# A change to a kernel

A Trainium2 kernel in raw Bass. Each change is traced through the code before it is run; then its result is given, and at the end why.

## The inputs

From the reference program:

~~~python
kernel_name = 'mk_prb_d1_jaxref_r4_0c5936'
_drawn_inputs = setup_inputs
def setup_inputs(seed: int=0):
    np.random.seed(seed)
    _w = jnp.asarray
    def _L0_attn_setup():
        import jax, jax.numpy as jnp
        import numpy as np
        HIDDEN = 512
        KEY = 512
        EPS = 1e-05
        key = jax.random.key(seed)
        k1, k2, k3 = jax.random.split(key, 3)
        B, S = (4, 512)
        x = jax.random.normal(k1, (B, S, HIDDEN), dtype=jnp.float32)
        bq = 1.0 / np.sqrt(HIDDEN)
        qkv = jax.random.uniform(k2, (HIDDEN, KEY * 3), minval=-bq, maxval=bq, dtype=jnp.float32)
        bo = 1.0 / np.sqrt(KEY)
        o_proj = jax.random.uniform(k3, (KEY, HIDDEN), minval=-bo, maxval=bo, dtype=jnp.float32)
        gamma = jnp.ones((HIDDEN,), dtype=jnp.float32)
        beta = jnp.zeros((HIDDEN,), dtype=jnp.float32)
        return {'x': x, 'qkv': qkv, 'o_proj': o_proj, 'gamma': gamma, 'beta': beta}
    _L0_attn_in = _L0_attn_setup()
    def _L0_ffn_setup():
        import jax, jax.numpy as jnp
        import numpy as np
        def _sparsify_2to4(h):
            B, S, I = h.shape
            g = h.reshape(B, S, I // 4, 4)
            a = jnp.abs(g)
            _, idx = jax.lax.top_k(a, 2)
            pos = jnp.arange(4)
            mask = (pos == idx[..., 0:1]) | (pos == idx[..., 1:2])
            return (g * mask.astype(g.dtype)).reshape(B, S, I)
        key = jax.random.key(seed)
        k1, k2, k3, k4 = jax.random.split(key, 4)
        B, S, H, I = (4, 512, 512, 2048)
        x = jax.random.normal(k1, (B, S, H), dtype=jnp.float32)
        w_gate = jax.random.normal(k2, (H, I), dtype=jnp.float32) / np.sqrt(H)
        w_up = jax.random.normal(k3, (H, I), dtype=jnp.float32) / np.sqrt(H)
        w_down = jax.random.normal(k4, (I, H), dtype=jnp.float32) / np.sqrt(I)
        return {'x': x, 'w_gate': w_gate, 'w_up': w_up, 'w_down': w_down}
    _L0_ffn_in = _L0_ffn_setup()
    _d = {'L0_attn_x': _L0_attn_in['x'], 'L0_attn_qkv': _L0_attn_in['qkv'], 'L0_attn_o_proj': _L0_attn_in['o_proj'], 'L0_attn_gamma': _L0_attn_in['gamma'], 'L0_attn_beta': _L0_attn_in['beta'], 'L0_ffn_w_gate': _L0_ffn_in['w_gate'], 'L0_ffn_w_up': _L0_ffn_in['w_up'], 'L0_ffn_w_down': _L0_ffn_in['w_down']}
    _x0 = _d['L0_attn_x']
    _d['L0_attn_x'] = jax.random.normal(jax.random.fold_in(jax.random.key(seed), 1), (1, 2048, 512), dtype=_x0.dtype)
    del _x0
    return _d
def setup_inputs(seed=0):
    import zlib
    import numpy as np
    out = dict(_drawn_inputs(seed))
    spreads = {'L0_attn_gamma': (1.0, 0.6), 'L0_attn_beta': (0.0, 0.526)}
    factors = {'L0_attn_qkv': 3.124, 'L0_attn_o_proj': 2.993}
    for name, (base, spread) in spreads.items():
        noise = np.random.default_rng([zlib.crc32(name.encode()), seed]).standard_normal(out[name].shape)
        drawn = base * np.exp(spread * noise) if base else spread * noise
        out[name] = jnp.asarray(drawn.astype(out[name].dtype))
    for name, factor in factors.items():
        out[name] = (out[name] * factor).astype(out[name].dtype)
    return out
~~~

## The kernel

This version passes the check below. Parts that the changes do not touch are left out, as marked.

~~~python
import concourse.bass as bass
from concourse import mybir
from contextlib import ExitStack
ALU = mybir.AluOpType
ACT = mybir.ActivationFunctionType
AX = mybir.AxisListType
F32 = mybir.dt.float32
F32R = mybir.dt.float32r
BF16 = mybir.dt.bfloat16
P = 128
W = 512
EPS = 1e-5
MASKED = -3.0e38
A11, A12, A22, S3, S1, S2, S4 = range(7)
B11, B21, B22, T1, T2, T3, T4 = range(7)
NOP = 7
def attention_ffn(nc, x, x_t, qkv_t, o_proj, gamma, beta, w_units, w_down, out):
    _, S, D = x.shape
    KT = D // P
    NT = S // P
    NCH = S // W
    TC = W // P
    G = 4
# ... lines 24 to 33 left out
    row_stats_dram = nc.dram_tensor("row_stats", (NCH, 4, TC, P), F32, kind="Internal").ap()
    xn_dram = nc.dram_tensor("xn_t", (NCH, KT, P, W), F32, kind="Internal").ap()
    resid_dram = nc.dram_tensor("resid", (NT, P, D), F32, kind="Internal").ap()
# ... lines 37 to 42 stand in the diff
    xh, z, v = ([fills(kind, c) for c in range(NCH)] for kind in ("xh", "z", "v"))
    x_stats, x_rstd, x_scale, row_turn, xw_load, row_store, row_spread, xt_load, xn_store = (
        [(kind, c, 0) for c in range(NCH)] for kind in ("x_stats", "x_rstd", "x_scale", "row_turn", "xw_load", "row_store",
                                                        "row_spread", "xt_load", "xn_store"))
    stat = [fills("stat", c) for c in range(NCH)]
    xh_pre, xn = ([fills(kind, c)[0:2] for c in range(NCH)] for kind in ("xh_pre", "xn"))
    exp = [("exp", n, 0) for n in range(NT)]
# ... lines 50 to 78 stand in the diff
            steps.append(("rows_store", i - 1, 0))
        steps += between.get(i, [])
        if i + 1 < NT:
# ... lines 82 to 94 left out
    for kind, n, k in steps:
        if kind == "row_turn":
            turn_no[kind, n] = len(turn_no)
        elif kind in ("head", "attend"):
# ... lines 99 to 104 left out
        elif kind in ("qk_weight", "vo_weight", "z", "v"):
# ... lines 106 to 108 left out
    with ExitStack() as ctx:
        def sem(name):
            return ctx.enter_context(nc.semaphore(name))
        KB = 1024
        base = (nc.sbuf_base + 31) // 32 * 32
        def at(name, offset, shape, dt):
            return nc.alloc_sbuf_tensor_at(name, shape, dt, offset=base + offset)
        bank = [ctx.enter_context(nc.psum_tensor(f"bank{b}", [P, W], F32)) for b in range(8)]
# ... lines 117 to 120 left out
        xt_raw = [[at(f"xt_raw{c}_{h}", o * KB, [P, 2, W], F32) for h, o in enumerate(pair)]
                  for c, pair in enumerate(((112, 116), (16, 20), (80, 84), (120, 124)))]
# ... lines 123 to 132 left out
        xw = [at(f"xw{i}", o * KB, [P, TC, D], F32) for i, o in enumerate((80, 120))]
        rows_wide = at("rows_wide", 88 * KB, [P, 4, TC, P], F32)
        spread = [at("spread0", 48 * KB, [P, 2, W], F32)] + [at(f"spread{c}", o * KB, [P, 4, W], F32) for c, o in ((1, 24), (2, 56), (3, 88))]
# ... lines 136 to 157 stand in the diff
        def small(name, cols, dt=F32):
            o = small_end[0]
# ... lines 160 to 176 left out
        turned = [(xT_hi[2], xT_lo[2]), (xT_hi[3], xT_lo[3]), (v_hi[1], v_lo[1]), (v_hi[0], v_lo[0])]
        affine_loaded = sem("affine_loaded")
        xw_loaded, xt_loaded = [sem("xw0_loaded"), sem("xw1_loaded")], [sem(f"xt_loaded{c}") for c in range(NCH)]
        row_stat_stored, spread_loaded = sem("row_stat_stored"), sem("spread_loaded")
        xn_stored = [sem(f"xn_stored{c}") for c in range(NCH)]
# ... lines 182 to 188 stand in the diff
        stats_ready, rstd_ready, rstd2_ready, scale_ready = sem("stats_ready"), sem("rstd_ready"), sem("rstd2_ready"), sem("scale_ready")
        rows_wide_ready, rows_turned, rows_kept = sem("rows_wide_ready"), sem("rows_turned"), sem("rows_kept")
        xh_scaled, xh_affine, xh_hi_ready, xh_ready = (sem(n) for n in ("xh_scaled", "xh_affine", "xh_hi_ready", "xh_ready"))
        xn_scaled, xn_ready = sem("xn_scaled"), [sem(f"xn_ready{c}") for c in range(NCH)]
        turn_full, turn_hi, turn_free = sem("turn_full"), sem("turn_hi"), sem("turn_free")
        prod_full, prod_hi, prod_free = sem("prod_full"), sem("prod_hi"), sem("prod_free")
        vec_step = sem("vec_step")
# ... lines 196 to 201 stand in the diff
        acc_loaded, out_stored = sem("acc_loaded"), sem("out_stored")
        full = [sem("gate_full"), sem("up_full")]
        kept = [sem("gate_kept"), sem("up_kept")]
        summed = [sem("gate_summed"), sem("up_summed")]
        silu_ready, hid_ready, mag_ready = sem("silu_ready"), sem("hid_ready"), sem("mag_ready")
        pick_step, picked, hs_hi_ready, hs_ready = sem("pick_step"), sem("picked"), sem("hs_hi_ready"), sem("hs_ready")
        down_full, added = sem("down_full"), sem("added")
        PICK = 11
        X_ORDER = (B11, B21, T2, T3, T1, B22, T4)
        F_P1, F_P2, F_P6, F_P7, F_P5, F_P3, F_P4, FILLS = 1, 2, 3, 4, 5, 6, 7, 7
# ... lines 212 to 225 stand in the diff
        def a_tile(n, r):
            return hid_a[(2 * n + r) % 6]
        def b_tile(n, r):
            return hid_b[(2 * n + r) % 8]
# ... lines 230 to 233 left out
        def dw_at(j):
            return dw if j < ND // 2 - 1 else dw_last
        def dw_raw_at(j):
            return dw_raw if j < ND // 2 - 1 else dw_last_raw
# ... lines 238 to 245 left out
        def a_free(n):
            return G * (2 * ((n - 3) // 2) + 1) if n >= 3 else 0
# ... lines 248 to 250 left out
        def _(sp):
# ... lines 252 to 260 left out
            def load_xt(c):
                for h in range(2):
                    sp.dma_start(xt_raw[c][h][:], xt_chunks[c][:, 2 * h:2 * h + 2, :]).then_inc(xt_loaded[c], 16)
            load_xt(0)
            sp.dma_start(xw[1][:], x_chunks[1]).then_inc(xw_loaded[1], 16)
            for n in range(2):
# ... lines 267 to 273 stand in the diff
                for h in range(2):
                    sp.dma_start(dw_raw_at(j)[:, h, 1, :, :], down_units[j % NJ, h]).then_inc(dw_loaded[h], 16)
# ... lines 276 to 302 left out
            load_X(0, B11, 0, 0)
            load_X(0, T3, 0, 1)
# ... lines 305 to 310 stand in the diff
            sp.wait_ge(resid_stored, 16 * NT)
            load_down(0)
            sp.dma_start(acc[:], resid_dram[0:2 * TC].rearrange("t p d -> p t d")).then_inc(acc_loaded, 16)
            for n in range(N_Q + 2):
                d = n - 2
                if n == NQ - 1:
# ... lines 317 to 320 left out
                    sp.wait_ge(full[1], FILLS * n + F_P7)
                    load_X(1, T3, 0, 3)
                    sp.wait_ge(full[1], FILLS * n + F_P3)
                    load_X(1, B22, 2, 3)
# ... lines 325 to 334 stand in the diff
                if d >= 0 and d % NQ >= NQ - 2:
                    for t in range(TC):
# ... lines 337 to 344 left out
        def _(pool):
# ... lines 346 to 353 left out
            done = 3
            def small_step(ins):
                nonlocal done
# ... lines 357 to 382 stand in the diff
                    pool.wait_ge(stats_ready, n + 1)
                    var, rstd = mean_var[:, own, 1], row_stat[:, n, 0, :, 0]
                    small_step(nc.gpsimd.tensor_scalar(var_eps[:, own], var, EPS, None, ALU.add))
                    nc.gpsimd.tensor_tensor(rstd, var_eps[:, own], neg_half[:], ALU.pow).then_inc(rstd_ready, 1)
                    pool.wait_ge(rstd_ready, n + 1)
                    small_step(nc.gpsimd.tensor_tensor(scaled_var[:, own], var, rstd, ALU.mult))
# ... lines 389 to 422 stand in the diff
                for n, ((l_hi, l_lo), (r_hi, r_lo)) in enumerate(pairs):
                    pe.matmul(dst, l_hi, r_hi, start=(n == 0 and flags.get("first", True)), stop=False)
                    pe.matmul(dst, l_hi, r_lo, start=False, stop=False)
                    last = pe.matmul(dst, l_lo, r_hi, start=False, stop=(n == len(pairs) - 1 and flags.get("last", True)))
# ... lines 427 to 466 left out
            for kind, n, k in steps:
                if kind in ("qk_weight", "vo_weight"):
                    left, right = (0, 1) if kind == "qk_weight" else (2, 3)
                    if k == 1:
                        continue
                    together = (0, 1) if k == 0 else (k,)
# ... lines 473 to 480 stand in the diff
                            if q == KT - 1:
                                last.then_inc(prod_full, 1)
                elif kind == "row_turn":
# ... lines 484 to 530 left out
            def block_product(m, n, w_op, x_op, dst, first):
                for kt in range(2):
                    u = wset[n % 2][:, 2 * m + kt, :, w_op, :]
                    x_hi, x_lo = X_hi[x_op][:, kt, :], X_lo[x_op][:, kt, :]
                    pe.matmul(dst[:], u[:, 0, :], x_hi, start=(first and kt == 0), stop=False, skip_group_check=True)
                    pe.matmul(dst[:], u[:, 0, :], x_lo, start=False, stop=False, skip_group_check=True)
                    last = pe.matmul(dst[:], u[:, 1, :], x_hi, start=False, stop=(kt == 1), skip_group_check=True)
                last.then_inc(full[m], 1)
            def gate_up(n):
                X, Y, Z = bank[0:2], bank[2:4], bank[4:6]
                new_X = n % NQ == 0
                def X_wait(i):
# ... lines 543 to 569 stand in the diff
                    pe.wait_ge(kept[m], 3 * n + 2)
                    block_product(m, n, S1, T1, X[m], False)
                X_wait(5)
                for m in range(2):
                    pe.wait_ge(kept[m], 3 * n + 3)
# ... lines 575 to 581 stand in the diff
                if i < ND - 3 or (i == ND - 3 and t < 2):
# ... lines 583 to 596 stand in the diff
                for t in range(TC):
# ... lines 598 to 618 left out
        def _(act):
# ... lines 620 to 624 left out
            def probs_hi(n, g):
# ... lines 626 to 628 left out
                    act.wait_ge(group_attended, gno - PT_RING + 1)
# ... lines 630 to 636 stand in the diff
            def down_hi(j):
                for h in range(2):
                    act.wait_ge(dw_loaded[h], 16 * (j + 1))
                    nc.scalar.copy(dw_at(j)[:, h, 0, :, :], dw_raw_at(j)[:, h, 1, :, :]).then_inc(dw_hi, 1)
            def X_halves(p, some):
                for i in some:
                    o = X_ORDER[i]
                    if o in (B11, B21, B22):
                        act.wait_ge(X_loaded[o], 16 * (p + 1))
                    else:
                        act.wait_ge(X_summed, 4 * p + {T1: 1, T2: 2, T4: 3, T3: 4}[o])
                    if p:
                        act.wait_ge(full[1], FILLS * (NQ - 1) + i + 1)
                    nc.scalar.copy(X_hi[o][:], X_raw[o][:]).then_inc(X_hi_ready, 1)
            affines = 0
            exp_done = set()
            for kind, n, k in steps:
# ... lines 654 to 690 left out
                elif kind == "head":
# ... lines 692 to 698 stand in the diff
                        if g == HEAD and n + 1 < NT and n + 1 not in exp_done:
                            exp_done.add(n + 1)
                            exponentials(n + 1)
                elif kind == "exp":
# ... lines 703 to 709 stand in the diff
                    act.wait_ge(hid_ready, wait_hid)
                if wait_hs:
                    act.wait_ge(hs_ready, wait_hs)
                nc.scalar.copy(dst[:], src[:]).then_inc(kept[m], 1)
            def magnitude(i, r):
                nc.scalar.activation(mag_at(i)[:, r, :], unit_of(down_half[i], r)[:], ACT.Abs).then_inc(mag_ready, 1)
            def kept_hi(i):
                for r in range(G):
# ... lines 718 to 724 stand in the diff
                if i >= 0:
                    act.wait_ge(down_full, TC * i)
                    for r in range(G):
# ... lines 728 to 755 stand in the diff
                    act.wait_ge(hid_ready, 4 * (n - 1) + 3)
# ... lines 757 to 768 stand in the diff
            magnitude(ND - 2, 1)
            act.wait_ge(hid_ready, 4 * (N_Q - 1) + 2)
            magnitude(ND - 2, 3)
# ... lines 772 to 782 left out
        def _(dve):
            made = [0]
            def step(ins):
                made[0] += 1
                ins.then_inc(vec_step, 1)
                return made[0]
            def probs_lo(n, g):
                no = turn_no["probs", n, g]
                width, slot = len(key_tiles(n)[g]) * P, group_no[n, g] % PT_RING
# ... lines 792 to 797 stand in the diff
                o = X_ORDER[i]
                dve.wait_ge(X_hi_ready, NOP * p + i + 1)
                nc.vector.tensor_tensor(X_lo[o][:], X_raw[o][:], X_hi[o][:].bitcast(F32), ALU.subtract).then_inc(X_ready, 1)
            def X_first(p):
                dve.wait_ge(X_loaded[B11], 16 * (p + 1))
                dve.wait_ge(X_loaded[3], 16 * (p + 1))
                if p:
                    dve.wait_ge(full[1], FILLS * (NQ - 1) + F_P5)
                X_sum(p, T1, T3, B11)
            def X_second(p):
                dve.wait_ge(X_loaded[B22], 16 * (p + 1))
                dve.wait_ge(X_summed, 4 * p + 1)
                X_sum(p, T2, B22, T1)
            def X_third(p):
                dve.wait_ge(X_loaded[B21], 16 * (p + 1))
                dve.wait_ge(X_summed, 4 * p + 2)
                if p:
                    dve.wait_ge(full[1], FILLS * (NQ - 1) + F_P4)
                X_sum(p, T4, B21, T2)
# ... lines 817 to 823 stand in the diff
                elif kind == "stat":
# ... lines 825 to 851 left out
                elif kind == "xh_pre":
# ... lines 853 to 857 left out
                    if n >= 2 and k == 0:
                        dve.wait_ge(xn_ready[0 if n == 2 else 2], 2)
                    part = xh_raw[n][:, 2 * k:2 * k + 2, :]
# ... lines 861 to 866 stand in the diff
                    if n >= 2:
# ... lines 868 to 882 left out
                elif kind == "scores":
# ... lines 884 to 900 left out
                    done = step(nc.vector.reduce_max(part_max[:, slot, parts:parts + 1], diagonal, AX.X))
                    dve.wait_ge(vec_step, done)
                    done = step(nc.vector.reduce_max(row_max[:, slot:slot + 1], part_max[:, slot, 0:parts + 1], AX.X))
                    dve.wait_ge(vec_step, done)
                    nc.vector.tensor_scalar(neg_max[:, slot:slot + 1], row_max[:, slot:slot + 1], -SCALE, None,
                                            ALU.mult).then_inc(max_ready, 1)
                elif kind == "head":
# ... lines 908 to 919 stand in the diff
                        probs_lo(n, g)
                    dve.wait_ge(rows_loaded[slot], 16 * (n // 2 + 1))
# ... lines 922 to 928 stand in the diff
                    dve.wait_ge(group_attended, group_no[n, len(key_tiles(n)) - 1] + 1)
                    nc.vector.scalar_tensor_tensor(out=rows[:, slot, :], in0=o_bank[:], scalar=inv_sum[:, n:n + 1],
                                                   in1=rows[:, slot, :], op0=ALU.mult, op1=ALU.add).then_inc(rows_ready, 1)
            def add_sum(m, n, src, fill, dst, snaps):
# ... lines 933 to 942 stand in the diff
                tile = (d % 2) * TC + t
                if i % NQ < 2 and t == 0:
                    dve.wait_ge(acc_loaded, 16 * (i // NQ + 1))
                if i == ND - 2:
                    dve.wait_ge(added, no - TC + 1)
                dve.wait_ge(down_full, no + 1)
                nc.vector.tensor_tensor(acc[:, tile, :], down_bank(i, t)[:], acc[:, tile, :], ALU.add).then_inc(added, 1)
# ... lines 950 to 976 left out
            def kept_lo(i, r):
                dve.wait_ge(hs_hi_ready, G * i + r + 1)
                nc.vector.tensor_tensor(hs_lo_at(i)[r][:], unit_of(down_half[i], r)[:], hs_hi_at(i)[:, r, :].bitcast(F32),
                                        ALU.subtract).then_inc(hs_ready, 1)
# ... lines 981 to 1009 stand in the diff
                dve.wait_ge(full[1], FILLS * n + F_P3)
                dve.wait_ge(silu_ready, 4 * n + 3)
                if b_free(n):
                    dve.wait_ge(hs_ready, b_free(n))
                if n == 1:
                    dve.wait_ge(resid_stored, 16 * NT)
# ... lines 1016 to 1021 stand in the diff
                    X_second(1)
                    X_third(1)
                    add_down(i, 1)
# ... lines 1025 to 1027 left out
                    add_down(i, 2)
                    X_lo_half(1, 1)
                    X_lo_half(1, 2)
# ... lines 1031 to 1036 stand in the diff
            i = ND - 3
            first_beats(i + 1)
# ... lines 1039 to 1090 left out
        args.append(nc.dram_tensor(name, a.shape, mybir.dt.from_np(a.dtype), kind="ExternalInput").ap())
# ... lines 1092 to 1095 left out
~~~

## The check

Each version is built for the chip and then run in the instruction-level simulator with its race detector on. The run must end, and the outputs must be finite and agree with the reference within bounds. A version can fail by a data race, a semaphore race, a deadlock, NaN or inf, wrong values, a read of memory that it has not written, or a refusal by the build. The simulator fills memory that was never written with NaN and refuses most reads of bytes that still belong to an earlier tile.

## Change 1, to the kernel above

~~~diff
--- before.py
+++ after.py
@@ -37,6 +37,7 @@
     NQ = 2 * NJ
     N_Q = 2 * NQ
     ND = N_Q
+    wop_dram = nc.dram_tensor("w_operands", (NQ, P, 4 * 2 * NOP * P), F32, kind="Internal").ap()
     def fills(kind, n):
         return [(kind, n, k) for k in range(KT)]
     qk, vo = fills("qk_weight", 0), fills("vo_weight", 0)
@@ -50,29 +51,28 @@
     split = [fills("split", m) for m in range(4)]
     steps = [step for k in range(KT) for step in (split[0][k], split[1][k])]
     steps += [*stat[0], x_stats[0], x_rstd[0], qk[0], qk[1], split[2][0], split[3][0], qk[2], split[2][1], split[3][1], qk[3],
-              xw_load[2], xt_load[1], split[2][2], split[3][2], split[2][3], split[3][3], x_scale[0], ("x_rows", 0, 0), vo[0], vo[1],
-              ("x_turn", 0, 0), *xh_pre[0], vo[2], xh[0][0], stat[1][0], xh[0][1], stat[1][1], vo[3], xh[0][2], stat[1][2], xh[0][3],
-              stat[1][3], x_stats[1], x_rstd[1], *xn[0], xw_load[3], *z[0][0:2], x_scale[1], z[0][2], row_turn[1], row_store[1], z[0][3],
-              ("scores", 0, 0), row_spread[1], exp[0], v[0][0], *stat[2][0:2]]
+              xw_load[2], xt_load[1], split[2][2], split[3][2], x_scale[0], ("x_rows", 0, 0), split[2][3], split[3][3],
+              ("x_turn", 0, 0), vo[0], vo[1], *xh_pre[0], vo[2], xh[0][0], stat[1][0], xh[0][1], stat[1][1], vo[3], xh[0][2], stat[1][2],
+              xh[0][3], stat[1][3], x_stats[1], x_rstd[1], xw_load[3], *z[0][0:2], x_scale[1], z[0][2], row_turn[1], row_store[1],
+              z[0][3], row_spread[1], ("scores", 0, 0), exp[0], v[0][0], xn[0][0], v[0][1], xn[0][1], xn_store[0]]
     before = {3: [z[1][0]]}
-    between = {3: [z[1][1], row_turn[2], row_store[2], *z[1][2:4], row_spread[2]],
-               7: z[2],
-               11: z[3]}
-    beside = {0: [v[0][1], *stat[2][2:4], x_stats[2], x_rstd[2], xt_load[2]],
-              1: [xh_pre[1][0], v[0][2], xh_pre[1][1]],
-              2: [*xh[1], v[0][3], x_scale[2], xn_store[0]],
-              3: [*xn[1], stat[3][0], stat[3][1]],
-              4: [v[1][0], stat[3][2], stat[3][3], x_stats[3], x_rstd[3], xt_load[3]],
-              5: [v[1][1], *xh_pre[2], x_scale[3], xn_store[1]],
-              6: [v[1][2], row_turn[3], row_store[3], *xh[2], row_spread[3]],
-              7: [v[1][3], *xn[2]],
-              8: [xn_store[2], v[2][0]],
-              9: [v[2][1], *xh_pre[3]],
-              10: [v[2][2], *xh[3], *xn[3]],
-              11: [v[2][3], xn_store[3]],
-              12: [*v[3], ("w_load", 0, 0)],
-              13: [("w_sum", 0, 0), ("w_sum", 0, 1), ("w_hi", 0, 0), ("w_hi", 0, 1), ("w_lo", 0, 0), ("w_lo", 0, 1)],
-              14: [("w_hi", 0, 2), ("w_hi", 0, 3), ("w_lo", 0, 2), ("w_lo", 0, 3)]}
+    between = {3: [z[1][1], x_scale[2], *z[1][2:4], v[1][0]],
+               7: [*z[2], v[2][0]],
+               11: [*z[3], v[3][0]]}
+    beside = {0: [v[0][2], xh_pre[1][0]],
+              1: [xh_pre[1][1], v[0][3], *xh[1][0:2]],
+              2: [*xh[1][2:4], *stat[2], x_stats[2], x_rstd[2], xt_load[2]],
+              3: [v[1][1], *stat[3], x_stats[3], x_rstd[3], xt_load[3]],
+              4: [v[1][2], row_turn[2], row_store[2], *xn[1], row_spread[2], xn_store[1], x_scale[3]],
+              5: [v[1][3], *xh_pre[2]],
+              6: [row_turn[3], row_store[3], *xh[2], row_spread[3], *xn[2], xn_store[2]],
+              8: [v[2][1]],
+              9: [v[2][2], *xh_pre[3]],
+              10: [v[2][3], *xh[3], *xn[3], xn_store[3]],
+              11: [v[3][1]],
+              12: [*v[3][2:4], ("w_load", 0, 0)],
+              13: [("w_sum", 0, 0), *fills("w_hi", 0)],
+              14: fills("w_lo", 0)}
     for i in range(NT):
         steps += [*before.get(i, []), ("head", i, 0)]
         if i >= 1:
@@ -136,22 +136,23 @@
         X_hi = [at(f"X_hi{o}", 8 * o * KB, [P, 2, W], F32R) for o in range(NOP)]
         X_lo = [at(f"X_lo{o}", (8 * o + 4) * KB, [P, 2, W], F32R) for o in range(NOP)]
         X_raw = [at(f"X_raw{o}", (8 * o + 4) * KB, [P, 2, W], F32) for o in range(NOP)]
-        beats_a, beats_b = at("beats_a", 56 * KB, [P, 2, W], BF16), at("beats_b", 58 * KB, [P, 2, W], BF16)
-        beats_c, pair_sum = at("beats_c", 60 * KB, [P, 2, W], BF16), at("pair_sum", 62 * KB, [P, 2, W], BF16)
+        beats_a, beats_b = at("beats_a", 160 * KB, [P, 2, W], BF16), at("beats_b", 162 * KB, [P, 2, W], BF16)
+        beats_c, pair_sum = at("beats_c", 164 * KB, [P, 2, W], BF16), at("pair_sum", 166 * KB, [P, 2, W], BF16)
         wset = [at("wset0", 128 * KB, [P, 4, 2, NOP, P], F32R), at("wset1", 64 * KB, [P, 4, 2, NOP, P], F32R)]
         wsum = [at("wsum0", 128 * KB, [P, 4, 2, NOP, P], F32), at("wsum1", 64 * KB, [P, 4, 2, NOP, P], F32)]
-        wsum_early = [at(f"wsum_early{m}", o * KB, [P, 2, NOP, P], F32) for m, o in enumerate((56, 168))]
+        wsum_early = at("wsum_early", 160 * KB, [P, 4, NOP, P], F32)
         acc = at("acc", 96 * KB, [P, 2 * TC, D], F32)
         dw = at("dw", 112 * KB, [P, 2, 2, 2, D], F32R)
-        dw_last = at("dw_last", 0, [P, 2, 2, 2, D], F32R)
-        dw_raw, dw_last_raw = at("dw_raw", 112 * KB, [P, 2, 2, 2, D], F32), at("dw_last_raw", 0, [P, 2, 2, 2, D], F32)
-        g_sum = [at(f"g_sum{i}", (160 + 2 * i) * KB, [P, W], F32) for i in range(4)]
+        dw_last = at("dw_last", 128 * KB, [P, 2, 2, 2, D], F32R)
+        dw_raw, dw_last_raw = at("dw_raw", 112 * KB, [P, 2, 2, 2, D], F32), at("dw_last_raw", 128 * KB, [P, 2, 2, 2, D], F32)
+        g_sum = [at(f"g_sum{i}", (56 + 2 * i) * KB, [P, W], F32) for i in range(4)]
         mag = at("mag", 168 * KB, [P, G, W], F32)
         hs_hi = at("hs_hi", 168 * KB, [P, G, W], F32R)
         hs_lo = [at(f"hs_lo{r}", o * KB, [P, W], F32R) for r, o in enumerate((156, 158, 92, 94))]
-        last_mag = [at(f"last_mag{i}", o * KB, [P, G, W], F32) for i, o in enumerate((128, 64))]
-        last_hi = [at(f"last_hi{i}", (o + 8) * KB, [P, G, W], F32R) for i, o in enumerate((128, 64))]
-        last_lo = [[at(f"last_lo{i}_{r}", (o + 16 + 2 * r) * KB, [P, W], F32R) for r in range(G)] for i, o in enumerate((128, 64))]
+        last_at = ((0, 8, 32), (64, 72, 80))
+        last_mag = [at(f"last_mag{i}", o[0] * KB, [P, G, W], F32) for i, o in enumerate(last_at)]
+        last_hi = [at(f"last_hi{i}", o[1] * KB, [P, G, W], F32R) for i, o in enumerate(last_at)]
+        last_lo = [[at(f"last_lo{i}_{r}", (o[2] + 2 * r) * KB, [P, W], F32R) for r in range(G)] for i, o in enumerate(last_at)]
         hid_a = [at(f"hid_a{i}", (176 + 2 * i) * KB, [P, W], F32) for i in range(6)]
         hid_b = [at(f"hid_b{i}", (188 + 2 * i) * KB, [P, W], F32) for i in range(8)]
         small_end = [204 * KB]
@@ -182,7 +183,6 @@
         w_loaded = [[sem(f"{m}_loaded{k}") for k in range(KT)] for m in ("wq", "wk", "wv", "wo")]
         w_hi_ready = [sem(f"{m}_hi_ready") for m in ("wq", "wk", "wv", "wo")]
         w_ready = [sem(f"{m}_ready") for m in ("wq", "wk", "wv", "wo")]
-        last_split_ready = sem("last_split_ready")
         resid_stored = sem("resid_stored")
         rows_loaded = [sem("rows_loaded0"), sem("rows_loaded1")]
         consts_ready, pool_step = sem("consts_ready"), sem("pool_step")
@@ -196,6 +196,7 @@
         max_ready, exp_ready, group_attended, rows_ready = sem("max_ready"), sem("exp_ready"), sem("group_attended"), sem("rows_ready")
         w_raw_loaded = [[sem(f"w_raw{i}_loaded{m}") for m in range(4)] for i in range(2)]
         w_step, w_summed, w_hi, w_op_ready = sem("w_step"), sem("w_summed"), sem("w_hi"), sem("w_op_ready")
+        set_stored, set_loaded = [sem("set0_stored"), sem("set1_stored")], [sem("set0_loaded"), sem("set1_loaded")]
         X_loaded = [sem(f"X_loaded{o}") for o in (0, 1, 2)] + [sem("X_loaded_b12")]
         X_summed, X_hi_ready, X_ready = sem("X_summed"), sem("X_hi_ready"), sem("X_ready")
         dw_loaded, dw_hi, dw_ready = [sem("dw_loaded0"), sem("dw_loaded1")], sem("dw_hi"), sem("dw_ready")
@@ -212,14 +213,10 @@
         block = ctx.enter_context(nc.Block())
         def w_raw(m, k):
             return (raw if m < 2 else first_raw)[:, m % 2, k * W:(k + 1) * W]
-        def pool_splits(m, k):
-            return m >= 2 and k == KT - 1
-        def split_done(m, k):
-            return (last_split_ready, m - 1) if pool_splits(m, k) else (w_ready[m], k + 1)
         def sums_at(q, m):
-            return wsum_early[m // 2][:, m % 2, :, :] if q == 1 else wsum[q % 2][:, m, 1, :, :]
-        def pair_at(q, h, o):
-            return wsum_early[h][:, :, o, :] if q == 1 else wsum[q % 2][:, 2 * h:2 * h + 2, 1, o, :]
+            return wsum_early[:, m, :, :] if q == 1 else wsum[q % 2][:, m, 1, :, :]
+        def sum_at(q, o):
+            return wsum_early[:, :, o, :] if q == 1 else wsum[q % 2][:, :, 1, o, :]
         def row_over(c, row):
             src = row_bank[row][:].rearrange("p (o w) -> p o w", o=1) if c == 0 and row >= 2 else spread[c][:, row:row + 1, :]
             return src.broadcast_to((P, 2, W))
@@ -267,7 +264,16 @@
                 sp.dma_start(rows[:, n, :], x_tiles[n]).then_inc(rows_loaded[n], 16)
             def load_set(q):
                 for m in range(4):
-                    sp.dma_start(sums_at(q, m)[:, 0:4, :], w_units[4 * (q % NQ) + m]).then_inc(w_raw_loaded[q % 2][m], 16)
+                    sp.dma_start(sums_at(q, m)[:, 0:4, :], w_units[4 * q + m]).then_inc(w_raw_loaded[q % 2][m], 16)
+            def flat(q):
+                return wset[q % 2][:].bitcast(F32).rearrange("p m h o i -> p (m h o i)")
+            def store_set(q):
+                sp.wait_ge(w_op_ready, 4 * q + 4)
+                sp.dma_start(wop_dram[q], flat(q)).then_inc(set_stored[q % 2], 16)
+            def load_made(n):
+                q = n % NQ
+                sp.wait_ge(set_stored[q % 2], 16 * (q // 2 + 1))
+                sp.dma_start(flat(n), wop_dram[q]).then_inc(set_loaded[n % 2], 16)
             def load_X(p, o, k0, c):
                 sp.dma_start(X_raw[o][:], xn_dram[c, k0:k0 + 2].rearrange("k p w -> p k w")).then_inc(X_loaded[3 if o == T3 else o], 16)
             def load_down(j):
@@ -305,6 +311,7 @@
             load_X(0, B22, 2, 1)
             load_X(0, B21, 2, 0)
             load_set(1)
+            store_set(0)
             sp.wait_ge(rows_ready, NT)
             sp.dma_start(resid_dram[NT - 1], rows[:, (NT - 1) % 2, :]).then_inc(resid_stored, 16)
             sp.wait_ge(group_attended, len(group_no))
@@ -325,10 +332,16 @@
                     load_X(1, B21, 2, 2)
                 if n + 2 < N_Q:
                     sp.wait_ge(full[1], FILLS * (n + 1))
-                    load_set(n + 2)
+                    if n + 2 < NQ:
+                        sp.wait_ge(set_stored[n % 2], 16 * (n // 2 + 1))
+                        load_set(n + 2)
+                    else:
+                        load_made(n + 2)
+                if n + 1 < NQ:
+                    store_set(n + 1)
                 if d >= 0 and d % 2 == 1 and d + 1 < ND:
                     if d + 1 == ND - 2:
-                        sp.wait_ge(full[1], FILLS * (N_Q - 1) + F_P2)
+                        sp.wait_ge(full[1], FILLS * (N_Q - 1))
                     else:
                         sp.wait_ge(down_full, TC * (d + 1))
                     load_down((d + 1) // 2)
@@ -357,26 +370,6 @@
                 done += 1
                 ins.then_inc(pool_step, 1)
                 pool.wait_ge(pool_step, done)
-            def sums(q, h):
-                s1, s2, s3, s4, a11, a12, a22 = (pair_at(q, h, o) for o in (S1, S2, S3, S4, A11, A12, A22))
-                for m in (2 * h, 2 * h + 1):
-                    pool.wait_ge(w_raw_loaded[q % 2][m], 16 * (q // 2 + 1))
-                nc.gpsimd.tensor_tensor(s1, s3, a22, ALU.add).then_inc(w_step, 1)
-                pool.wait_ge(w_step, 3 * (2 * q + h) + 1)
-                nc.gpsimd.tensor_tensor(s2, s1, a11, ALU.subtract).then_inc(w_step, 1)
-                nc.gpsimd.tensor_tensor(s3, a11, s3, ALU.subtract).then_inc(w_step, 1)
-                pool.wait_ge(w_step, 3 * (2 * q + h) + 3)
-                nc.gpsimd.tensor_tensor(s4, a12, s2, ALU.subtract).then_inc(w_summed, 1)
-            def operands_lo(q, m):
-                pool.wait_ge(w_hi, 4 * q + m + 1)
-                nc.gpsimd.tensor_tensor(wset[q % 2][:, m, 1, :, :], sums_at(q, m), wset[q % 2][:, m, 0, :, :].bitcast(F32),
-                                        ALU.subtract).then_inc(w_op_ready, 1)
-            def down_lo(j):
-                for h in range(2):
-                    pool.wait_ge(dw_hi, 2 * j + h + 1)
-                    nc.gpsimd.tensor_tensor(dw_at(j)[:, h, 1, :, :], dw_raw_at(j)[:, h, 1, :, :], dw_at(j)[:, h, 0, :, :].bitcast(F32),
-                                            ALU.subtract).then_inc(dw_ready, 1)
-            xn_scales = 0
             for kind, n, k in steps:
                 if kind == "x_rstd":
                     own = slice(n * TC, (n + 1) * TC)
@@ -389,34 +382,6 @@
                     small_step(nc.gpsimd.tensor_tensor(norm_var[:, own], scaled_var[:, own], rstd, ALU.mult))
                     small_step(nc.gpsimd.tensor_scalar(norm_var_eps[:, own], norm_var[:, own], EPS, None, ALU.add))
                     nc.gpsimd.tensor_tensor(rstd2[:, own], norm_var_eps[:, own], neg_half[:], ALU.pow).then_inc(rstd2_ready, 1)
-                elif kind == "split" and pool_splits(n, k):
-                    pool.wait_ge(w_hi_ready[n], k + 1)
-                    nc.gpsimd.tensor_tensor(turned[n][1][:, k, :], w_raw(n, k), turned[n][0][:, k, :].bitcast(F32),
-                                            ALU.subtract).then_inc(last_split_ready, 1)
-                elif kind == "xn":
-                    if n == 0:
-                        pool.wait_ge(rows_kept, 2)
-                        pool.wait_ge(xt_loaded[n], 32)
-                    pool.wait_ge(xh_scaled, 2 * (n + 1))
-                    t = xt_raw[n][k]
-                    nc.gpsimd.tensor_tensor(t[:], t[:], row_over(n, 0), ALU.mult).then_inc(xn_scaled, 1)
-                    xn_scales += 1
-                    pool.wait_ge(xn_scaled, xn_scales)
-                    nc.gpsimd.tensor_tensor(t[:], t[:], row_over(n, 1), ALU.add).then_inc(xn_ready[n], 1)
-                elif kind == "w_sum":
-                    sums(n, k)
-                elif kind == "w_lo":
-                    operands_lo(n, k)
-            for q in range(1, N_Q):
-                sums(q, 0)
-                sums(q, 1)
-                operands_lo(q, 0)
-                operands_lo(q, 1)
-                if q % 2 == 1 and q >= 3:
-                    down_lo((q - 3) // 2)
-                operands_lo(q, 2)
-                operands_lo(q, 3)
-            down_lo(ND // 2 - 1)
         @block.tensor
         def _(pe):
             def three(dst, pairs, **flags):
@@ -473,8 +438,8 @@
                     dst = {m: bank_of_product(prod_no[kind, n, m]) for m in together}
                     for q in range(KT):
                         if k == 0:
-                            pe.wait_ge(*split_done(left, q))
-                            pe.wait_ge(*split_done(right, q))
+                            pe.wait_ge(w_ready[left], q + 1)
+                            pe.wait_ge(w_ready[right], q + 1)
                         for m in together:
                             last = three(dst[m][:], [(cols(turned[left], q, m * P, (m + 1) * P), cols(turned[right], q, 0, W))],
                                          first=(q == 0), last=(q == KT - 1))
@@ -543,27 +508,29 @@
                     if new_X:
                         pe.wait_ge(X_ready, NOP * (n // NQ) + i + 1)
                 X_wait(0)
-                pe.wait_ge(w_op_ready, 4 * n + 2)
+                if n < NQ:
+                    pe.wait_ge(w_op_ready, 4 * n + 2)
+                else:
+                    pe.wait_ge(set_loaded[n % 2], 16 * ((n - NQ) // 2 + 1))
                 if n:
                     pe.wait_ge(silu_ready, 4 * (n - 1) + 3)
                 block_product(0, n, A11, B11, X[0], True)
                 if n:
                     pe.wait_ge(hid_ready, 4 * (n - 1) + 3)
-                pe.wait_ge(w_op_ready, 4 * n + 4)
+                if n < NQ:
+                    pe.wait_ge(w_op_ready, 4 * n + 4)
                 block_product(1, n, A11, B11, X[1], True)
                 X_wait(1)
                 for m in range(2):
-                    if n:
-                        pe.wait_ge(summed[m], 3 * (n - 1) + 1)
-                    block_product(m, n, A12, B21, Y[m], True)
+                    pe.wait_ge(kept[m], 3 * n + 1)
+                    block_product(m, n, A12, B21, Y[m], False)
                 X_wait(2)
                 for m in range(2):
-                    pe.wait_ge(kept[m], 3 * n + 1)
                     block_product(m, n, S2, T2, X[m], False)
                 X_wait(3)
                 for m in range(2):
                     if n:
-                        pe.wait_ge(summed[m], 3 * (n - 1) + 3)
+                        pe.wait_ge(summed[m], 2 * (n - 1) + 2)
                     block_product(m, n, S3, T3, Z[m], True)
                 X_wait(4)
                 for m in range(2):
@@ -575,7 +542,7 @@
                     block_product(m, n, S4, B22, X[m], False)
                 X_wait(6)
                 for m in range(2):
-                    pe.wait_ge(summed[m], 3 * n + 2)
+                    pe.wait_ge(summed[m], 2 * n + 1)
                     block_product(m, n, A22, T4, Z[m], False)
             def bank_free(i, t):
                 no, last = TC * i + t, N_Q - 1
@@ -583,14 +550,17 @@
                     if no >= 2:
                         pe.wait_ge(added, no - 1)
                 elif i == ND - 3:
-                    pe.wait_ge(summed[t - 2], 3 * last + 1)
+                    if t == 2:
+                        pe.wait_ge(silu_ready, 4 * last + 1)
+                    else:
+                        pe.wait_ge(hid_ready, 4 * last + 1)
                 elif i == ND - 2:
                     if t == 0:
                         pe.wait_ge(silu_ready, 4 * last + 3)
                     elif t == 1:
                         pe.wait_ge(hid_ready, 4 * last + 3)
                     else:
-                        pe.wait_ge(summed[t - 2], 3 * last + 3)
+                        pe.wait_ge(summed[t - 2], 2 * last + 2)
                 else:
                     pe.wait_ge(added, TC * (ND - 3) + t + 1)
             def down(i):
@@ -630,7 +600,7 @@
                 width = len(key_tiles(n)[g]) * P
                 nc.scalar.copy(pT_hi[:, gno % PT_RING, 0:width], turn_bank[no % TURN_RING][:, 0:width]).then_inc(turn_hi, 1)
             def operands_hi(q, m):
-                act.wait_ge(w_summed, 2 * q + m // 2 + 1)
+                act.wait_ge(w_summed, q + 1)
                 if q == 1:
                     act.wait_ge(group_attended, len(group_no))
                 nc.scalar.copy(wset[q % 2][:, m, 0, :, :], sums_at(q, m)).then_inc(w_hi, 1)
@@ -692,7 +662,7 @@
                     for g in groups_of(kind, n):
                         probs_hi(n, g)
                     if n == NT - 1:
-                        X_halves(0, range(4))
+                        X_halves(0, range(2))
                 elif kind == "attend":
                     for g in groups_of(kind, n):
                         probs_hi(n, g)
@@ -703,7 +673,7 @@
                     if n not in exp_done:
                         exp_done.add(n)
                         exponentials(n)
-            X_halves(0, range(4, NOP))
+            X_halves(0, range(2, NOP))
             def snapshot(m, n, fill, src, dst, wait_hid, wait_hs):
                 act.wait_ge(full[m], FILLS * n + fill)
                 if wait_hid:
@@ -718,7 +688,7 @@
                     act.wait_ge(picked, G * i + r + 1)
                     nc.scalar.copy(hs_hi_at(i)[:, r, :], unit_of(down_half[i], r)[:]).then_inc(hs_hi_ready, 1)
             def last_silu(n):
-                act.wait_ge(summed[0], 3 * n + 3)
+                act.wait_ge(summed[0], 2 * n + 2)
                 nc.scalar.activation(g_sum[1][:], g_sum[1][:], ACT.Silu).then_inc(silu_ready, 1)
             for n in range(N_Q):
                 i = n - 2
@@ -728,28 +698,30 @@
                         if r % 2 == 0:
                             act.wait_ge(hid_ready, 4 * (2 * (i // 2) + r // 2 + 1))
                         magnitude(i, r)
-                snapshot(0, n, F_P1, bank[0], g_sum[0], 4 * (n - 1) + 1 if n else 0, 0)
-                snapshot(1, n, F_P1, bank[1], a_tile(n, 0), 0, a_free(n))
-                act.wait_ge(summed[0], 3 * n + 1)
-                nc.scalar.activation(g_sum[0][:], g_sum[0][:], ACT.Silu).then_inc(silu_ready, 1)
-                down_next = n >= 2 and n % 2 == 0
-                if n + 1 < N_Q:
+                snapshot(0, n, F_P1, bank[0], bank[2], 4 * (n - 1) + 1 if n else 0, 0)
+                snapshot(1, n, F_P1, bank[1], bank[3], 0, 0)
+                act.wait_ge(full[0], FILLS * n + F_P2)
+                nc.scalar.activation(g_sum[0][:], bank[2][:], ACT.Silu).then_inc(silu_ready, 1)
+                early = n == 0 or 3 <= n < NQ - 1
+                if early:
                     operands_hi(n + 1, 0)
                     operands_hi(n + 1, 1)
                 snapshot(0, n, F_P6, bank[0], g_sum[1], 4 * (n - 1) + 4 if n else 0, 0)
-                snapshot(1, n, F_P6, bank[1], a_tile(n, 1), 0, 0)
-                if down_next:
+                snapshot(1, n, F_P6, bank[1], a_tile(n, 1), 0, a_free(n))
+                if early or n == 1:
+                    for m in range(2 if early else 0, 4):
+                        operands_hi(n + 1, m)
+                if n >= 4 and n % 2 == 0:
                     down_hi(n // 2 - 1)
-                elif n + 1 < N_Q:
-                    operands_hi(n + 1, 2)
-                    operands_hi(n + 1, 3)
+                elif n == N_Q - 1:
+                    down_hi(ND // 2 - 1)
                 snapshot(0, n, F_P5, bank[0], g_sum[2], 4 * (n - 1) + 2 if n else 0, 0)
                 if n == 1:
                     act.wait_ge(resid_stored, 16 * NT)
                 snapshot(1, n, F_P5, bank[1], b_tile(n, 1), 0, b_free(n))
                 if i >= 0:
                     kept_hi(i)
-                act.wait_ge(summed[0], 3 * n + 2)
+                act.wait_ge(summed[0], 2 * n + 1)
                 nc.scalar.activation(g_sum[2][:], g_sum[2][:], ACT.Silu).then_inc(silu_ready, 1)
                 act.wait_ge(full[0], FILLS * n + F_P3)
                 if n:
@@ -757,12 +729,13 @@
                 nc.scalar.activation(g_sum[3][:], bank[0][:], ACT.Silu).then_inc(silu_ready, 1)
                 if n < N_Q - 1:
                     last_silu(n)
-                if down_next:
-                    operands_hi(n + 1, 2)
-                    operands_hi(n + 1, 3)
+                if n == 1:
+                    down_hi(0)
+                elif n == 2:
+                    for m in range(4):
+                        operands_hi(n + 1, m)
                 if n == NQ - 1:
                     X_halves(1, range(NOP))
-            down_hi(ND // 2 - 1)
             act.wait_ge(hid_ready, 4 * (N_Q - 1))
             act.wait_ge(full[1], FILLS * (N_Q - 1))
             magnitude(ND - 2, 0)
@@ -792,6 +765,25 @@
                 dve.wait_ge(turn_hi, group_no[n, g] + 1)
                 nc.vector.tensor_tensor(pT_lo[:, slot, 0:width], turn_bank[no % TURN_RING][:, 0:width], pT_hi[:, slot, 0:width].bitcast(F32),
                                         ALU.subtract).then_inc(turn_free, 1)
+            def sums(q):
+                s1, s2, s3, s4, a11, a12, a22 = (sum_at(q, o) for o in (S1, S2, S3, S4, A11, A12, A22))
+                for m in range(4):
+                    dve.wait_ge(w_raw_loaded[q % 2][m], 16 * (q // 2 + 1))
+                nc.vector.tensor_tensor(s1, s3, a22, ALU.add).then_inc(w_step, 1)
+                dve.wait_ge(w_step, 3 * q + 1)
+                nc.vector.tensor_tensor(s2, s1, a11, ALU.subtract).then_inc(w_step, 1)
+                nc.vector.tensor_tensor(s3, a11, s3, ALU.subtract).then_inc(w_step, 1)
+                dve.wait_ge(w_step, 3 * q + 3)
+                nc.vector.tensor_tensor(s4, a12, s2, ALU.subtract).then_inc(w_summed, 1)
+            def operands_lo(q, m):
+                dve.wait_ge(w_hi, 4 * q + m + 1)
+                nc.vector.tensor_tensor(wset[q % 2][:, m, 1, :, :], sums_at(q, m), wset[q % 2][:, m, 0, :, :].bitcast(F32),
+                                        ALU.subtract).then_inc(w_op_ready, 1)
+            def down_lo(j):
+                for h in range(2):
+                    dve.wait_ge(dw_hi, 2 * j + h + 1)
+                    nc.vector.tensor_tensor(dw_at(j)[:, h, 1, :, :], dw_raw_at(j)[:, h, 1, :, :], dw_at(j)[:, h, 0, :, :].bitcast(F32),
+                                            ALU.subtract).then_inc(dw_ready, 1)
             def X_sum(p, dst, a, b):
                 nc.vector.tensor_tensor(X_raw[dst][:], X_raw[a][:], X_raw[b][:], ALU.subtract).then_inc(X_summed, 1)
             def X_lo_half(p, i):
@@ -817,7 +809,7 @@
             def X_fourth(p):
                 X_sum(p, T3, B22, T3)
             for kind, n, k in steps:
-                if kind == "split" and not pool_splits(n, k):
+                if kind == "split":
                     dve.wait_ge(w_hi_ready[n], k + 1)
                     nc.vector.tensor_tensor(turned[n][1][:, k, :], w_raw(n, k), turned[n][0][:, k, :].bitcast(F32),
                                             ALU.subtract).then_inc(w_ready[n], 1)
@@ -861,6 +853,17 @@
                     done = step(nc.vector.tensor_tensor(part, xt_raw[n][k][:], row_over(n, 2), ALU.mult))
                     dve.wait_ge(vec_step, done)
                     nc.vector.tensor_tensor(part, part, row_over(n, 3), ALU.add).then_inc(xh_scaled, 1)
+                elif kind == "xn":
+                    t = xt_raw[n][k]
+                    if n == 0:
+                        dve.wait_ge(rows_kept, 2)
+                    done = step(nc.vector.tensor_tensor(t[:], t[:], row_over(n, 0), ALU.mult))
+                    dve.wait_ge(vec_step, done)
+                    nc.vector.tensor_tensor(t[:], t[:], row_over(n, 1), ALU.add).then_inc(xn_ready[n], 1)
+                elif kind == "w_sum":
+                    sums(n)
+                elif kind == "w_lo":
+                    operands_lo(n, k)
                 elif kind == "row_turn":
                     no = turn_no[kind, n]
                     dve.wait_ge(turn_full, no + 1)
@@ -908,12 +911,6 @@
                     for g in groups_of(kind, n):
                         probs_lo(n, g)
                     inverse_made = step(nc.vector.reciprocal(inv_sum[:, n:n + 1], row_sum[:, n:n + 1]))
-                    if n == NT - 1:
-                        X_first(0)
-                        X_second(0)
-                        X_third(0)
-                        X_fourth(0)
-                        dve.wait_ge(X_summed, 4)
                 elif kind == "attend":
                     slot = n % 2
                     for g in groups_of(kind, n):
@@ -922,7 +919,15 @@
                     rows_scaled = step(nc.vector.tensor_scalar(rows[:, slot, :], rows[:, slot, :], one_rstd[:, n:n + 1],
                                                                neg_mean_rstd[:, n:n + 1], ALU.mult, ALU.add))
                     if n == NT - 1:
-                        for i in range(NOP):
+                        X_first(0)
+                        X_second(0)
+                        X_third(0)
+                        X_fourth(0)
+                        dve.wait_ge(X_summed, 4)
+                        for i in range(4):
+                            X_lo_half(0, i)
+                        sums(1)
+                        for i in range(4, NOP):
                             X_lo_half(0, i)
                     dve.wait_ge(vec_step, inverse_made)
                     dve.wait_ge(vec_step, rows_scaled)
@@ -933,10 +938,16 @@
                 dve.wait_ge(full[m], FILLS * n + fill)
                 dve.wait_ge(kept[m], 3 * n + snaps)
                 nc.vector.tensor_tensor(dst[:], src[:], dst[:], ALU.add).then_inc(summed[m], 1)
+            def first_hidden(n):
+                dve.wait_ge(silu_ready, 4 * n + 1)
+                dve.wait_ge(full[1], FILLS * n + F_P2)
+                if a_free(n):
+                    dve.wait_ge(hs_ready, a_free(n))
+                nc.vector.tensor_tensor(a_tile(n, 0)[:], g_sum[0][:], bank[3][:], ALU.mult).then_inc(hid_ready, 1)
             def hidden(n, result, sums, silu, up):
                 dve.wait_ge(silu_ready, 4 * n + result)
                 if sums:
-                    dve.wait_ge(summed[1], 3 * n + sums)
+                    dve.wait_ge(summed[1], 2 * n + sums)
                 nc.vector.tensor_tensor(up[:], silu[:], up[:], ALU.mult).then_inc(hid_ready, 1)
             def add_down(i, t):
                 no, d = TC * i + t, down_half[i]
@@ -981,29 +992,41 @@
             def last_block(n):
                 add_sum(0, n, bank[4], F_P4, g_sum[1], 3)
                 add_sum(1, n, bank[5], F_P4, a_tile(n, 1), 3)
-                hidden(n, 4, 3, g_sum[1], a_tile(n, 1))
+                hidden(n, 4, 2, g_sum[1], a_tile(n, 1))
             for n in range(N_Q):
                 i = n - 2
                 picks = i >= 0
                 if picks:
                     first_beats(i)
-                add_sum(0, n, bank[2], F_P2, g_sum[0], 1)
-                add_sum(1, n, bank[3], F_P2, a_tile(n, 0), 1)
-                if picks:
                     last_beats(i)
-                hidden(n, 1, 1, g_sum[0], a_tile(n, 0))
+                first_hidden(n)
                 if picks:
                     count_beats(i)
                     keep(i, 0)
                     keep(i, 1)
+                if n == 0:
+                    operands_lo(1, 0)
+                    operands_lo(1, 1)
+                elif n <= 2:
+                    sums(n + 1)
+                if n == 1:
+                    for m in range(4):
+                        operands_lo(2, m)
+                if n >= 4 and n % 2 == 0:
+                    down_lo(n // 2 - 1)
+                elif n == N_Q - 1:
+                    down_lo(ND // 2 - 1)
                 add_sum(0, n, bank[4], F_P7, g_sum[2], 3)
                 add_sum(1, n, bank[5], F_P7, b_tile(n, 1), 3)
+                if n == 0:
+                    operands_lo(1, 2)
+                    operands_lo(1, 3)
                 if picks:
                     keep(i, 2)
                     keep(i, 3)
                     kept_lo(i, 0)
                     kept_lo(i, 1)
-                hidden(n, 2, 2, g_sum[2], b_tile(n, 1))
+                hidden(n, 2, 1, g_sum[2], b_tile(n, 1))
                 if picks:
                     kept_lo(i, 2)
                     kept_lo(i, 3)
@@ -1016,6 +1039,8 @@
                 nc.vector.tensor_tensor(b_tile(n, 0)[:], g_sum[3][:], bank[1][:], ALU.mult).then_inc(hid_ready, 1)
                 if n < N_Q - 1:
                     last_block(n)
+                if n == 1:
+                    down_lo(0)
                 if n == NQ - 1:
                     X_first(1)
                     add_down(i, 0)
@@ -1031,6 +1056,17 @@
                     add_down(i, 3)
                     for o in range(3, NOP):
                         X_lo_half(1, o)
+                elif picks and n < NQ - 1:
+                    operands_lo(n + 1, 0)
+                    operands_lo(n + 1, 1)
+                    add_down(i, 0)
+                    operands_lo(n + 1, 2)
+                    operands_lo(n + 1, 3)
+                    add_down(i, 1)
+                    add_down(i, 2)
+                    if n + 2 < NQ:
+                        sums(n + 2)
+                    add_down(i, 3)
                 elif picks and n < N_Q - 1:
                     for t in range(TC):
                         add_down(i, t)
~~~

### Trace

1. Hunks in order.
 - `wop_dram` is added in DRAM, 8 sets.
 - The attention step lists are reordered.
 - SBUF: `beats_*` and `pair_sum` go to 160-168 KiB, `wsum_early` to 160-174, `g_sum` to 56-64, `dw_last` to 128, and `last_*` to 0/8/32 and 64/72/80.
 - `last_split_ready` is removed; `set_stored[2]` and `set_loaded[2]` are added.
 - SP gains `store_set` and `load_made`.
 - Pool loses sums, low halves, `xn` and the last split; DVE gains them.
 - PE: P2 accumulates into banks 2-3 with `first=False`, and the `summed` counts go from 3 to 2 per set.
 - ACT: the P1 snapshot goes to banks 2 and 3, and silu reads bank 2.
 - DVE: `first_hidden`, `last_beats` moved, new interleaving.

2. `xn` on DVE. The Pool version waited on `xh_scaled`, `xt_loaded` and `rows_kept`. Does DVE have the same cover? `xh_pre` reads `xt_raw[n][k]` on DVE before `xn` in every chunk: `*xh_pre[0]` before `xn[0][0]`; `xh_pre[1]` at beside 0 and 1, `*xn[1]` at 4; `xh_pre[2]` at 5, `*xn[2]` at 6; `xh_pre[3]` at 9, `*xn[3]` at 10. The in-place multiply follows those reads, each of which `xh_pre` awaits by its own `dve.wait_ge(vec_step, done)`, `rows_kept` is still awaited for n = 0, and the same wait in `xn` separates multiply from add. Closed.

3. The waits of `xh_pre` on `xn_ready[0]` and `xn_ready[2]` are now self-waits. `xn[0]` is issued before beside 5 and `xn[2]` at 6, before 9, so both increments precede the waits. No deadlock.

4. Aliases. `wsum_early` is 4*7*128*4 = 14336 bytes, 160-174 KiB. It serves q = 1 only. DVE finishes `operands_lo(1, 3)` in trip 0, while beats and mag start at trip 2. What occupies 160-168 during attention lies in left-out lines and stays undecided. `g_sum` at 56-64 reuses the old early/beats area; `spread[2]` there is last read by `xn[2]` at beside 6.

5. Tail buffers. `last_mag0` covers slot 0 (B11, P1), `last_hi0` slot 1 (B21, P2), `last_lo0` slot 4 (T2, P6). ACT has already waited through P5 and P3 of set 15. `dw_last` at 128 covers wset0, last used by set 14; SP waits `FILLS * (N_Q - 1)` = 105, so set 14 is complete. Closed.

6. Semaphore counts. Fills into banks 4-5 give `summed` = 2n+1 after P7 and 2n+2 after P4. PE waits 2(n-1)+2 before P7 and 2n+1 before P4; `hidden` uses 1 and 2. `w_summed` is q+1 and `w_step` 3q+1, 3q+3. All agree.

7. Banks 2-3. Trip n: ACT writes bank 2 after `hid_ready` 4(n-1)+1, by which time DVE has read bank 3 of n-1; ACT's own silu read bank 2 earlier. PE waits `kept[m]` 3n+1 before P2, and silu/hidden wait for F_P2. Access order holds. Does P2 add to the snapshot? The Trainium skill's PSUM page says ACT writes do not change the written bits, so P2 adds only where the bit is set. From n = 1 on, trip 0's P2 has set every column. For n = 0 it depends on the last attention matmul in banks 2-3, whose lines are left out; this is a residual risk of wrong values.

8. Production of operands. Trip 0: ACT makes hi(1,0..3), DVE lo(1,0..3). Trip 1: sums(2), hi(2), lo(2). Trip 2: sums(3), hi(3) at ACT's end, lo(3), sums(4). Trips 3 to 6: hi(n+1), lo(n+1), and sums(n+2) up to set 7. `load_set(4)` waits full[1] >= 21, met by trip 2's own P4 before sums(4). `store_set(3)` comes after that load on SP, so no cycle forms.

9. SP, first trips. Prelude: `store_set(0)` waits `w_op_ready` 4, reads wset0. n = 0: full[1] >= 7, `set_stored[0]` >= 16, then `load_set(2)` writes wset0; `store_set(1)` follows. n = 4: `set_stored[0]` >= 48 (store of set 4), `load_set(6)`. n = 5: `set_stored[1]` >= 48, `load_set(7)`, then `store_set(6)` waits `w_op_ready` 28 and issues a DMA reading all of wset0, which will bring `set_stored[0]` to 64.

10. SP, n = 6: full[1] >= 49, n+2 = 8 is not below NQ, so `load_made(8)`. There q = 0 and the wait is `set_stored[q % 2], 16 * (q // 2 + 1)` = 16, met since the store of set 0. The DMA then writes `flat(8)`, which is wset0. Is the store of set 6, reading wset0, known to be complete? full[1] >= 49 is PE's count, not the store's. Both are DMAs issued by SP; the skill's DMA page says two DMAs on one engine or queue are not ordered and only the completion semaphore orders them.

11. Could another wait imply it? `set_stored` is new, so its waits are all in the diff. The only ones demanding 64 are `load_made(14)` at n = 12 and `load_made(15)` at n = 13. PE, ACT and DVE never wait on it. The read by store 6 and the write by load 8 stay unordered. The same happens with store 7 (issued at n = 6) and `load_made(9)` at n = 7, which waits only for `set_stored[1]` >= 16.

12. DRAM side: `load_made(14)` waits 64 before reading slot 6, `load_made(10)` 32, so those reads follow their stores. Within each parity, earlier stores are complete before later ones are issued, so the sums are not ambiguous.

13. Weighing. The wset0 overlap between the store of set 6 and the reload for set 8 is missing an ordering edge on every schedule, even if the transfer would normally be long finished. The bit state of banks 2-3 at n = 0 is only possible and rests on left-out lines. The forecast is a data race on wset0, met first at SP trip 6.

Verdict before the run: it fails with a data race (chance of passing: 20 in 100).

### Result

The version passed the check. It also gave the right result on a Trainium2 chip.

## Why change 1 passed

A near version failed with a data race:

~~~text
RaceCondition: Single-core race (core 0)
READ(X_raw0_109) without proper synchronization with prior op WRITE(X_lo0_102) which is DVE instruction #359, but this READ is only synchronized with DVE instructions through #354.
Prior Instruction I-6684 : DVE TensorTensor wait:S[X_hi_ready]>=1 out=[dt.float32r@X_lo0_102_set:[[1024, 128], [1, 1024]]] in=[dt.float32@X_raw0_109_set:[[1024, 128], [1, 1024]], dt.float32@X_hi0_95_set:[[1024, 128], [1, 1024]]] op=AluOpType.subtract  update:S[X_ready]++1
[cut]
~~~

From that version to this one:

~~~diff
--- before.py
+++ after.py
@@ -920,6 +920,4 @@
                                                                neg_mean_rstd[:, n:n + 1], ALU.mult, ALU.add))
                     if n == NT - 1:
-                        X_lo_half(0, 0)
-                        X_lo_half(0, 1)
                         X_first(0)
                         X_second(0)
@@ -927,6 +925,6 @@
                         X_fourth(0)
                         dve.wait_ge(X_summed, 4)
-                        X_lo_half(0, 2)
-                        X_lo_half(0, 3)
+                        for i in range(4):
+                            X_lo_half(0, i)
                         sums(1)
                         for i in range(4, NOP):
~~~

The easiest place to break is the last `attend` step on DVE. `X_raw[o]` and `X_lo[o]` share the offset `(8 * o + 4) * KB`, so `X_lo_half(0, i)` overwrites the raw operand in place. The sums still need those operands:
- `X_sum(p, T1, T3, B11)` reads B11.
- `X_sum(p, T4, B21, T2)` reads B21.

This version issues `X_first` to `X_fourth`, then `dve.wait_ge(X_summed, 4)`, and only then the first four low halves.

The near version ran `X_lo_half(0, 0)` and `X_lo_half(0, 1)` first. Its message names the write of `X_lo0_102`, gated by `X_hi_ready>=1`, and a read of `X_raw0_109`. The reader is cut off; likely it is `X_first`. B11 would also hold its low half by then. The code gives the overlap. The Trainium skill's Vector page gives the rule that DVE's drain does not make a same-engine read after write safe.

The reload of wset0 for set 8 holds too. `store_set(6)` only reads wset0, and `load_made(8)` follows it on SP with the same 128-partition split. The DMA page says that within one queue of one SDMA engine, when a later descriptor completes, an earlier one has finished reading. That this is why the checker accepts the pair is likely, not shown.

The trace in hindsight. Step 10 went wrong. It counted the waits correctly: `load_made(8)` needs only 16 on `set_stored[0]`. It then took "not ordered" from the DMA page for every pair. The earlier DMA there, `sp.dma_start(wop_dram[q], flat(q))`, reads wset0, and only the later one writes it. The page withholds the guarantee for the earlier write, not for the earlier read. Both transfers use `flat` over 128 partitions from SP, so each partition should go through the same ring. Step 11's "unordered" and step 13's "on every schedule" fall with it; step 12's counts stand.

No step visited the `attend` hunk, where `X_first(0)` to `X_fourth(0)` were moved beside `X_lo_half(0, i)` over aliased tiles. The shared offsets and `dve.wait_ge(X_summed, 4)` would have shown the real risk and its closure. Step 7 left the written bits of banks 2 and 3 at n = 0 open. The chip run gave a right result there, though the deciding matmul is not printed.

To carry over. When DVE work that overwrites a raw tile in place is moved, check that every sum reading that tile is issued and awaited first. For two same-shaped DMAs on one HWDGE queue, separate an earlier read from an earlier write before calling them unordered.
